# A change to a kernel

A Trainium2 kernel in raw Bass. Each change is traced through the code before it is run; then its result is given, and at the end why.

## The inputs

From the reference program:

~~~python
kernel_name = 'mk_vit_tower_postln_d2_tok_img1024_r4_194d34'
~~~

The reference program's inputs, by name, type and shape:

~~~text
x: float32 [8, 256, 64, 2]
L0_tok_log_dt: float32 [256]
L0_tok_inv_A_real: float32 [256, 64]
L0_tok_A_imag: float32 [256, 64]
L0_tok_B_ri: float32 [256, 64, 2]
L0_attn_Wqkv: float32 [256, 768]
L0_attn_Wout: float32 [256, 256]
L0_attn_head_scales: float32 [8]
L0_attn_head_dirs: float32 [8, 3]
L0_ffn_ln_g: float32 [256]
L0_ffn_ln_b: float32 [256]
L0_ffn_wq: float32 [256, 256]
L0_ffn_wk: float32 [256, 256]
L0_ffn_wv: float32 [256, 256]
L0_ffn_wo: float32 [256, 256]
L0_ffn_gate_w: float32 [8, 256]
L0_ffn_w1: float32 [8, 256, 1024]
L0_ffn_b1: float32 [8, 1024]
L0_ffn_w2: float32 [8, 1024, 256]
L0_ffn_b2: float32 [8, 256]
L1_attn_Wq: float32 [256, 128]
L1_attn_Wk: float32 [256, 128]
L1_attn_Wv: float32 [256, 256]
L1_attn_Wgk1: float32 [256, 16]
L1_attn_Wgk2: float32 [16, 128]
L1_attn_bgk2: float32 [128]
L1_attn_Wg: float32 [256, 256]
L1_attn_Wo: float32 [256, 256]
L1_attn_gw: float32 [64]
L1_ffn_W1: float32 [8, 256, 1024]
L1_ffn_b1: float32 [8, 1024]
L1_ffn_W2: float32 [8, 1024, 256]
L1_ffn_b2: float32 [8, 256]
L1_ffn_Wg: float32 [256, 8]
L1_ffn_bg: float32 [8]
~~~

## The kernel

This version passes the check below. Parts that the changes do not touch are left out, as marked.

~~~python
import numpy as np
from contextlib import ExitStack
import concourse.bass as bass
from concourse import mybir
fp32 = mybir.dt.float32
f32r = mybir.dt.float32r
bf16 = mybir.dt.bfloat16
i32 = mybir.dt.int32
u32 = mybir.dt.uint32
ALU = mybir.AluOpType
ACT = mybir.ActivationFunctionType
AX = mybir.AxisListType
P = 128
B, T, D = 8, 256, 256
# ... lines 15 to 21 left out
    def mark(self, ins):
        self.n += 1
        ins.then_inc(self.sem, 1)
        return ins
    def step(self, ins):
        self.mark(ins)
        self.eng.wait_ge(self.sem, self.n)
# ... lines 29 to 31 left out
class Weights:
    def __init__(self, nc, ctx, whole, io):
        def sb(name, shape):
            return ctx.enter_context(nc.sbuf_tensor(name, shape, fp32))
# ... lines 36 to 71 left out
class Constants:
    PARTS = {"q_hi": (0, 2), "q_lo": (1, 3), "k_hi": (0, 3), "k_lo": (1, 2)}
    N_POOL, N_ONES = 12, 5
    def __init__(self, nc, ctx, whole):
        def sb(name, shape, dt=fp32):
            return ctx.enter_context(nc.sbuf_tensor(name, shape, dt))
        self.in_place, self.ready = whole.enter_context(nc.semaphore("c_in_place")), whole.enter_context(nc.semaphore("c_ready"))
# ... lines 79 to 90 left out
    def by_pool(self, pool, g, ident):
        done = self.in_place
        g.memset(self.onesr[:, :], 1.0).then_inc(done, 1)
        g.tensor_copy(self.identb[:, :], ident[:, :]).then_inc(done, 1)
# ... lines 95 to 102 left out
        g.affine_select(out=self.mask_s[:, :], in_=self.mask_s[:, :], compare_op=ALU.is_ge, fill=NEG,
                        base=0, pattern=[[-1, P]], channel_multiplier=1).then_inc(done, 1)
        g.affine_select(out=self.mask_t[:, :], in_=self.mask_t[:, :], compare_op=ALU.is_ge, fill=NEG,
                        base=0, pattern=[[1, P]], channel_multiplier=-1).then_inc(done, 1)
        g.affine_select(out=self.mask_g[:, :], in_=self.mask_g[:, :], compare_op=ALU.is_ge, fill=0.0,
                        base=0, pattern=[[1, P]], channel_multiplier=-1).then_inc(done, 1)
# ... lines 109 to 142 left out
def s4_tokens(nc, ctx, whole, x, log_dt, inv_a_real, a_imag, b_ri, h0, ident, xs, weights, consts):
    CH, HF, NB, NA = B, T // P, 64, 4
    HP, GT = P, 32
    GROUPS = ((0, 32), (32, 32), (64, 32), (96, 16), (112, 16))
    NG = len(GROUPS)
# ... lines 148 to 152 left out
    def sb(name, shape, dt=fp32):
        return ctx.enter_context(nc.sbuf_tensor(name, shape, dt))
# ... lines 155 to 175 left out
    ps = [ctx.enter_context(nc.psum_tensor(f"s4_ps{i}", [P, 512], fp32)) for i in range(5)]
# ... lines 177 to 180 left out
    def sem(n):
        return whole.enter_context(nc.semaphore(n))
# ... lines 183 to 212 left out
    with nc.Block() as block:
        @block.sync
        def _(sp):
            sp.dma_start(ea[:, 0:HF], log_dt).then_inc(loaded, 16)
            sp.dma_start(ea[:, HF:].rearrange("p (f n) -> p f n", f=HF),
                         inv_a_real.rearrange("(f p) n -> p f n", p=P)).then_inc(loaded, 16)
            sp.dma_start(aim[:, :, :], a_imag.rearrange("(f p) n -> p f n", p=P)).then_inc(loaded, 16)
            sp.dma_start(bin_[:, :, :, :], b_ri.rearrange("(f p) n r -> p f n r", p=P)).then_inc(loaded, 16)
# ... lines 221 to 223 left out
            for dst, src in weights.loads:
                sp.dma_start(dst, src).then_inc(weights.loaded, 16)
            for n in range(HF * NG - 1):
                g, f = n // HF, n % HF
                sp.wait_ge(copied, n + 1)
# ... lines 229 to 233 left out
            for k in range(4):
                sp.wait_ge(stored[k], 16 * J * len(range(k, NG * HF, 4)))
        @block.gpsimd
        def _(pool):
            nc.gpsimd.memset(ident[:, :], 0.0).then_inc(constants, 1)
            pool.wait_ge(constants, 1)
            nc.gpsimd.affine_select(out=ident[:, :], in_=ident[:, :], compare_op=ALU.not_equal, fill=1.0,
                                    base=0, pattern=[[-1, P]], channel_multiplier=1).then_inc(constants, 1)
# ... lines 242 to 264 left out
        def _(dve):
# ... lines 266 to 317 left out
            for g in range(NG):
# ... lines 319 to 321 left out
                for k in range(3, 6):
# ... lines 323 to 325 left out
                    base = [p8[:, i, tok, :] if k == 3 else pg[:, i, :, 0:n] for i in range(2)]
# ... lines 327 to 331 left out
        def _(act):
# ... lines 333 to 336 left out
            for k in range(4):
                act.wait_ge(transposed, k + 1)
                nc.scalar.copy(xT[:, k // 2, k % 2 * 4:k % 2 * 4 + 4, :],
                               ps[k][:, :].rearrange("p (c t) -> p c t", c=4)).then_inc(columns, 1)
# ... lines 341 to 384 left out
        def _(pe):
# ... lines 386 to 405 left out
            for g in range(NG):
# ... lines 407 to 411 left out
                for i in range(ti):
                    for part in range(2):
                        for j in range(J):
                            t = j * ti + i
                            for f in range(HF):
                                rows = slice(64 * f, 64 * f + 64)
                                lhs = csn[g % 2][rows, t] if part else cs[g % 2][rows, 0, t]
                                last = nc.tensor.matmul(
                                    ps_out[f][j * M:(j + 1) * M, i * NB:(i + 1) * NB],
# ... lines 421 to 426 stand in the diff
    def __call__(self, name):
        if name not in self.all:
            self.all[name] = self.ctx.enter_context(self.nc.semaphore(f"{self.prefix}_{name}"))
# ... lines 430 to 451 left out
ST_LAG = 5
# ... lines 453 to 455 left out
REGIONS = 8 * B * T
class Gates:
    E = 8
    DX = D + 4
    ROW, FIRST, SHARE, MORE = range(D, D + 4)
    def __init__(self, nc, ctx, weights_loads, io):
        def sb(name, shape, dt=fp32):
            return ctx.enter_context(nc.sbuf_tensor(name, shape, dt))
        E = self.E
        self.tt_b = sb("tt_b", [P, DC, TOK])
        self.hbx = [sb(f"hb{i}", [P, NTB, self.DX]) for i in range(3)]
        self.lo, self.pr, self.eq, self.oh1, self.oh2, self.both, self.pre = (
            sb(f"g_{n}", [P, NTB, E]) for n in ("lo", "pr", "eq", "oh1", "oh2", "both", "pre"))
        self.counts = sb("g_counts", [P, 2, NTB, E])
        self.run = [sb(f"g_run{i}", [P, E]) for i in range(2)]
        self.m1, self.m2, self.ix, self.dd = (sb(f"g_{n}", [P, NTB]) for n in ("m1", "m2", "ix", "dd"))
# ... lines 472 to 479 left out
        self.kind, self.pair, self.local, self.index = kind, pair, local, index
# ... lines 481 to 485 left out
        self.bb, self.head = local // self.heads, local % self.heads
# ... lines 487 to 490 left out
        self.group = index // 8
# ... lines 492 to 494 left out
        self.first = first
class Plan:
# ... lines 497 to 536 left out
    def __init__(self):
        self.units, self.slots = [], []
        self.base, self.start = {}, {}
        work = {"x": [], "a": [], "b": []}
        for item in self.X_ORDER:
# ... lines 542 to 545 left out
            kind, pair = item
# ... lines 547 to 571 left out
        def after(stage, p, k, then, q, n, way=.1):
# ... lines 573 to 595 left out
    def schedule(self, work, needs):
        tail = {side: [0.0] * len(slots) for side, slots in work.items()}
        moved = True
        while moved:
            moved = False
            for side, slots in work.items():
                for k in reversed(range(len(slots))):
                    pe, dve, act, linked, _ = slots[k]
# ... lines 604 to 611 left out
        at = {side: 0 for side in work}
# ... lines 613 to 616 left out
        while any(at[side] < len(work[side]) for side in work):
# ... lines 618 to 630 left out
            _, side = min((t, side) for begin, t, side in ready if begin <= soon)
# ... lines 632 to 652 left out
        self.followed, at = {}, {side: 0 for side in work}
# ... lines 654 to 657 left out
    def two(self, slot, lag):
        at = slot - lag
# ... lines 660 to 667 left out
class BankUses:
    def __init__(self, tickets):
        self.at, self.freed, self.fills = {}, [], []
        act, dve, fills = ({"a": 0, "b": 0} for _ in range(3))
        for side, _, name, p in tickets:
# ... lines 673 to 695 left out
def main_loop(nc, ctx, whole, io, h0, xs, heads, ident, weights, consts, gates, claim):
    plan = Plan()
    uses = BankUses(plan.tickets)
    def sb(name, shape, dt=fp32, c=ctx):
        return c.enter_context(nc.sbuf_tensor(name, shape, dt))
# ... lines 701 to 705 left out
    gt = gates
# ... lines 707 to 713 left out
    mx = sb("mx", [P, 2, 3, 8])
    mrow = sb("mrow", [P, 2, T], f32r)
# ... lines 716 to 733 left out
    rs = {s: [sb(f"rs{i}_{s}", [P, 16]) for i in range(3)] for s in "ab"}
# ... lines 735 to 745 left out
    scores_ps = ctx.enter_context(nc.psum_tensor("scores_ps", [P, 2, 512], fp32))
    turned_ps = ctx.enter_context(nc.psum_tensor("turned_ps", [P, 2, 512], fp32))
    ps = [scores_ps[:, 0, :], scores_ps[:, 1, :], turned_ps[:, 0, :], turned_ps[:, 1, :]] + \
        [ctx.enter_context(nc.psum_tensor(f"ps{i}", [P, 512], fp32)) for i in range(4, 8)]
    sg = Signals(nc, whole, "m")
    mixture = claim()
# ... lines 752 to 761 left out
    def acted(eng, name, p):
        side, n, _ = uses.done(name, p)
        eng.wait_ge(sg("y_act_" + side), n)
    def added(eng, name, p):
        side, _, n = uses.done(name, p)
# ... lines 767 to 772 left out
    def _(sp):
# ... lines 774 to 778 left out
        def load_w(p, i):
# ... lines 780 to 782 left out
            dst, sem, _ = w_slot(p, i)
# ... lines 784 to 803 left out
        def load_heads(p, bb):
# ... lines 805 to 807 left out
            sp.wait_ge(sg("nat_out"), 192 * p)
            sp.wait_ge(sg("st_full"), half_free(p, bb))
            for w, (dst, which) in enumerate(((q1, "q"), (k1, "k"))):
                for j in range(2):
                    rows = heads[p, w + (w & j)].rearrange("t (a r i) n -> r i (t a) n", a=4, r=4)
                    for r in range(4):
                        at = 32 * r + 16 * j
                        sp.dma_start(dst[at:at + 16, bb, :, :].bitcast(fp32), rows[r, :, :, bb * T:(bb + 1) * T])\
                            .then_inc(sg(f"heads_in{bb}"), 16)
        def x_stream():
            for s in range(len(plan.slots)):
# ... lines 819 to 822 left out
                if s == plan.start["X0", 1] + 7 + AV_LAG:
                    sp.wait_ge(sg("av_done"), plan.base["X0", 1] + 16)
# ... lines 825 to 850 left out
        def y1a(p):
# ... lines 852 to 857 left out
            if more:
                sp.wait_ge(sg("b2_used"), p + 1)
# ... lines 860 to 867 left out
        def y1b(p):
            if p == PAIRS - 1:
                sp.wait_ge(sg("h2"), PAIRS)
                sp.wait_ge(sg("slots"), PAIRS - 1)
# ... lines 872 to 877 left out
        sp.dma_start(b1r[:, :], io["L0_ffn_b1"].rearrange("e (c p) -> (e c) p", p=P)).then_inc(sg("b1_in"), 16)
# ... lines 879 to 881 left out
    def _(pool):
# ... lines 883 to 886 left out
        E = gt.E
# ... lines 888 to 893 left out
        g.memset(gt.run[0][:, :], 0.0).then_inc(sg("gate_constants"), 1)
# ... lines 895 to 907 left out
        def x_stream():
            for s in range(len(plan.slots)):
                us = plan.two(s, 0)
# ... lines 911 to 913 left out
        def scatter(p):
# ... lines 915 to 919 left out
            for tb in range(NTB):
                for k in range(2):
                    g.indirect_dma_start(out=xs[:, :],
                                         out_offset=bass.IndirectOffsetOnAxis(gt.slot[:, p, k, tb:tb + 1], 0),
                                         in_=gt.hbx[p % 3][:, tb, :], in_offset=None).then_inc(sg("scattered"), 16)
        def stream(side):
            for stage, p in plan.ORDER[side]:
                for k in range(len(plan.STAGES[stage])):
                    if stage == "Y1b" and k == 26:
                        scatter(p)
# ... lines 930 to 940 stand in the diff
                    acted(pe, "q1", u.pair)
                    added(pe, "k1", u.pair)
                if not u.causal and u.head == 0 and u.pair == 0:
                    acted(pe, f"ks{u.bb}2", u.pair)
                    added(pe, f"ks{u.bb}3", u.pair)
                elif not u.causal and u.head == 0:
                    pe.wait_ge(sg(f"heads_in{u.bb}"), 16 * 16 * u.pair)
                if u.index:
                    pe.wait_ge(sg("s_max"), u.index // 2)
            if vs:
                if vs[0].index:
                    pe.wait_ge(sg("st_exp"), vs[0].index // 2)
                pe.wait_ge(sg("mrow"), vs[0].group + 1)
# ... lines 954 to 979 left out
        def scores_t(v, kt):
# ... lines 981 to 985 left out
            else:
                mm(bank[:, kt * T:(kt + 1) * T], k1[r, v.bb, v.tile, kt * P:(kt + 1) * P], q1[r, v.bb, v.tile, :],
                   start=kt == 0, stop=False, skip_group_check=True)
        def add_maxima(v):
            r = slice(v.row, v.row + 32)
            bank, rows, which = ps[2 + v.index % 2], mrow[r, v.group % 2, :], pick[r, v.lane, :]
            if v.causal:
                mm(bank[:, 0:T], which, rows, start=False, stop=False, skip_group_check=True)
                mm(bank[:, T:3 * P], which, mrow[r, v.group % 2, P:T], start=False, stop=False, skip_group_check=True)
            else:
                mm(bank[:, :].rearrange("p (k n) -> p k n", k=2), which, rows.unsqueeze(1).to_broadcast([32, 2, T]),
                   start=False, stop=True, skip_group_check=True).then_inc(sg("st_full"), 1)
        def mask_blocks(bank, mask, signal):
            mm(bank[:, :].rearrange("p (b k) -> p b k", b=2)[:, :, 0:P], identb[:, :],
               mask[:, :].unsqueeze(1).to_broadcast([P, 2, P]), start=False, stop=True,
# ... lines 1001 to 1011 stand in the diff
            rows_asked[0] = group + 1
        def values(u):
            k = u.step
            if k:
                pe.wait_ge(sg("acc"), k)
            pe.wait_ge(sg("st_exp"), u.index // 2 + 1)
            if not u.causal:
                pe.wait_ge(sg("padded"), pads[u.group])
            elif u.local == 1:
                acted(pe, "v1", u.pair)
            for kt in range(2):
                for i in range(u.quad):
                    w = plan.units[u.index - u.quad + 1 + i]
# ... lines 1025 to 1033 left out
        def outputs_t(u):
# ... lines 1035 to 1037 left out
            if rows_asked[0]:
                pe.wait_ge(sg("mrow"), rows_asked[0])
# ... lines 1040 to 1061 left out
        def take(name, p):
            n = uses.at[name, p]
            if n >= 2:
                side, act, dve = uses.freed[n - 2]
                if act:
                    pe.wait_ge(sg("y_act_" + side), act)
                if dve:
                    pe.wait_ge(sg("y_dve_" + side), dve)
            return ps[6 + n % 2]
        def evicted(name, p):
            side, act, dve = uses.done(name, p)
            if act:
# ... lines 1074 to 1085 stand in the diff
                for tb in range(NTB):
                    last = tr(bank[:, tb * P:(tb + 1) * P], src[:, tb, c * P:(c + 1) * P], ident[:, :])
                last.then_inc(sg("y_full_" + uses.full(name + "0", p)[0]), 1)
        def features(name, p, w, side, rows=P):
            bank = take(name, p)
            for c in range(DC):
                last = mm(bank[0:rows, :], w[:, c, :], tt[side][:, c, :], start=c == 0, stop=c == DC - 1)
            last.then_inc(sg("y_full_" + uses.full(name, p)[0]), 1)
        def tokens(name, p, w, n, side):
            bank = take(name, p)
            for tb in (2 * n, 2 * n + 1):
                for c in range(DC):
                    last = mm(bank[:, (tb % 2) * D:(tb % 2 + 1) * D], tt[side][:, c, tb * P:(tb + 1) * P], w[:, c, :],
# ... lines 1099 to 1137 left out
                yield
            if p == 0:
                evicted("n3", p)
                yield from spreading(p, 0)
# ... lines 1142 to 1147 stand in the diff
                            for i in range(2):
                                r = slice(32 * (j2 + i), 32 * (j2 + i) + 32)
                                last = mm(banks[i][:, t * T:(t + 1) * T], spread[which + part][r, :],
                                          nat[which + part][r, t, bb * T:(bb + 1) * T], start=part == "_hi",
# ... lines 1152 to 1157 left out
        def y1a(p):
            pe.wait_ge(sg("norm"), plan.norms["X1", p])
# ... lines 1160 to 1165 left out
            for e in range(E_IT):
# ... lines 1167 to 1181 left out
                for bb in range(2):
                    bank = take(f"down{e}{bb}", p)
                    for f in range(FT0):
                        if bb == 0 and f % 2 == 0:
                            evicted(f"up{e}{f // 2}", p)
                        last = mm(bank[:, 0:D], hid[:, e, f, bb * P:(bb + 1) * P], w2[:, f, :], start=f == 0,
# ... lines 1188 to 1191 left out
                    yield
            for _ in range(2):
                yield
        def y1b(p):
# ... lines 1196 to 1205 stand in the diff
            bank = take("z", p)
            evicted("u", p)
            mm(bank[:, :], wt.gwgk2[:, :], u1[:, :], start=True, stop=True).then_inc(sg("y_full_" + side), 1)
            yield
            for tb in range(NTB):
                bank = take(f"vg{tb}", p)
                for c in range(DC):
                    last = mm(bank[:, :], tt[side][:, c, tb * P:(tb + 1) * P], wt.gwvg[:, c, :], start=c == 0, stop=c == DC - 1)
# ... lines 1214 to 1219 left out
            bank = take("kt", p)
            evicted("gk", p)
            for bb in range(2):
                last = tr(bank[:, bb * P:(bb + 1) * P], ks[:, 2 * bb * P:(2 * bb + 1) * P], ident[:, :])
            last.then_inc(sg("y_full_" + side), 1)
# ... lines 1225 to 1231 stand in the diff
                        last = mm(banks[i][:, tb * P:(tb + 1) * P], ks[h * DK:(h + 1) * DK, tb * P:(tb + 1) * P],
                                  qs[h * DK:(h + 1) * DK, tb * P:(tb + 1) * P], start=True, stop=True)
                        if tb == NTB - 1:
                            last.then_inc(sg("y_full_" + side), 1)
                yield
            bank = take("state", p)
            busy_last(p, 1)
            evicted("kt", p)
            for bb in range(2):
                last = mm(bank[:, bb * D:(bb + 1) * D], kT[:, bb, :], vg[:, 2 * bb, :], start=True, stop=True)
# ... lines 1242 to 1244 left out
            for bb in range(2):
                bank = take(f"o{bb}", p)
                for k in range(2):
                    tb = 2 * bb + k
                    if k:
# ... lines 1250 to 1252 left out
                        mm(bank[:, D:], qs[:, tb * P:(tb + 1) * P], sd[:, bb, :], start=True, stop=False,
                           skip_group_check=True)
                    for h in range(NHG):
                        last = mm(bank[:, k * D + h * DV:k * D + (h + 1) * DV], g4[:, h, tb * P:(tb + 1) * P],
                                  vg[:, tb, h * DV:(h + 1) * DV], start=k == 0, stop=True, skip_group_check=True)
                last.then_inc(sg("y_full_" + side), 1)
                yield
# ... lines 1260 to 1265 stand in the diff
                yield
            busy_last(p, 6)
            pe.wait_ge(sg("h3"), p + 1)
            transposes(hb[p % 3], "gx_t", p)
# ... lines 1270 to 1272 left out
            bank = take("gs", p)
            for tb in range(NTB):
                for c in range(DC):
                    last = mm(bank[:, tb * gt.E:(tb + 1) * gt.E], tt[side][:, c, tb * P:(tb + 1) * P], gt.wg[:, c, :],
                              start=c == 0, stop=c == DC - 1)
            last.then_inc(sg("y_full_" + side), 1)
# ... lines 1279 to 1286 stand in the diff
            busy_last(p, 18)
            yield
        def a_stream():
            for stage, p in plan.ORDER["a"]:
                yield from {"Y3": y3, "Y2": y2, "Y2d": y2, "Y2s": y2s, "Y1b": y1b}[stage](p)
        def b_stream():
            for stage, p in plan.ORDER["b"]:
                yield from {"Y1a": y1a, "Y1b": y1b}[stage](p)
# ... lines 1295 to 1300 stand in the diff
    @block.scalar
    def _(act):
        sc = nc.scalar
        def x_stream():
            for s in range(len(plan.slots)):
                u = plan.last(s, MT_LAG)
                if u and u.ends_group:
                    act.wait_ge(sg("mt_full"), u.group + 1)
                    if u.group >= 2:
                        act.wait_ge(sg("st_full"), 8 * (u.group - 1))
                    sc.copy(mrow[:, u.group % 2, :], ps[5][:, T:]).then_inc(sg("mrow"), 1)
                u = plan.last(s, AV_LAG + 1)
                if u and u.ends_quad:
                    act.wait_ge(sg("av_done"), u.index + 1)
                    if u.step >= 2:
                        act.wait_ge(sg("o_full"), u.step - 1)
                    sc.copy(acc[u.step % 2][:, :], ps[4][:, 0:T]).then_inc(sg("acc"), 1)
                vs = plan.two(s, ST_LAG)
                if vs:
                    v = vs[1]
                    act.wait_ge(sg("st_full"), v.index + 1)
                    if v.index >= PT_RING:
                        old = plan.units[v.index - PT_RING]
                        act.wait_ge(sg("av_done"), old.index - old.local % old.quad + old.quad)
                    wide = 3 * P if v.causal else 2 * T
                    sc.activation(pt[v.index // 2 % (PT_RING // 2)][:, :, 0:wide], turned_ps[:, :, 0:wide], ACT.Exp)\
                        .then_inc(sg("st_exp"), 1)
# ... lines 1328 to 1336 left out
        def y3(p):
            turned("h", p, "a")
            yield
            if p >= 2:
                act.wait_ge(sg("st_full"), plan.base["X0", p - 1 - (p == 2)] + 16)
# ... lines 1342 to 1344 left out
            if p >= 2:
                act.wait_ge(sg("av_done"), plan.base["X0", p - 1 - (p == 2)] + 16)
# ... lines 1347 to 1350 left out
        def y2(p):
# ... lines 1352 to 1361 left out
            for n in range(2):
                third = (2 * p + n) % 3
                if 2 * p + n >= 3:
                    q, b = divmod(2 * p + n - 3, 2)
                    act.wait_ge(sg("av_done"), plan.base["X1", q] + 32 * (b + 1))
# ... lines 1367 to 1399 left out
        def zero_rows(q):
            act.dma_start(xs[0:REGIONS, :].rearrange("(e q r) d -> q e r d", e=gt.E, q=PAIRS)[q],
                          xs[REGIONS:REGIONS + B * T // PAIRS, :].unsqueeze(0)
                          .to_broadcast([gt.E, B * T // PAIRS, gt.DX])).then_inc(sg("zeros"), 16)
        def y1b(p):
# ... lines 1405 to 1454 left out
            sc.activation(gt.pr[:, :, :], gt.lo[:, :, :], ACT.Exp).then_inc(sg("g_exps"), 1)
            yield
            act.wait_ge(sg("g_two"), p + 1)
            sc.activation(gt.dd[:, :], gt.m2[:, :], ACT.Exp).then_inc(sg("g_exps"), 1)
# ... lines 1459 to 1472 left out
        sc.copy(b1c[:, :], ps[0][:, 0:8 * FT0]).then_inc(sg("b1_in_place"), 1)
        plan.weave(x_stream(), a_stream(), b_stream())
    @block.vector
    def _(dve):
        v = nc.vector
        led = []
        def maxima(us):
            u, blocks = us[0], 3 if us[0].causal else 2
            dve.wait_ge(sg("s_full"), u.index + 2)
            v.tensor_reduce(mx[:, u.group % 2, 0:blocks, u.n:u.n + 2].rearrange("p b n -> p n b"),
                            scores_ps[:, :, 0:blocks * (P if u.causal else T)]
                            .rearrange("p n (b k) -> p n b k", b=blocks),
                            AX.X, ALU.max, negate=True).then_inc(sg("s_max"), 1)
# ... lines 1486 to 1492 left out
        def x_stream():
            s = Counted(dve, sg("x_steps"))
            def split(u):
                i = u.group % 2
                dve.wait_ge(sg("s_max"), u.index // 2 + 1)
                if u.causal:
                    s.step(v.tensor_tensor(mx[:, i, 1, :], mx[:, i, 1, :], mx[:, i, 2, :], ALU.min))
                if u.group >= 2:
                    dve.wait_ge(sg("mt_full"), u.group - 1)
# ... lines 1502 to 1506 left out
                for b in range(2):
                    rows = mx_hl[:, i, b, :].rearrange("p (g r) -> p r g", g=4)
                    raw = mx[:, i, b, :].rearrange("p (e g) -> p e g", e=2)
                    v.tensor_tensor(rows[:, 1:5:2], raw, rows[:, 0:4:2].bitcast(fp32), ALU.subtract)\
                        .then_inc(sg("mx_split"), 1)
            def normalise(u):
# ... lines 1513 to 1519 left out
                v.tensor_tensor(heads_out[u.kind][:, 2 * u.bb:2 * u.bb + 2, h * u.dim:(h + q) * u.dim]
                                .rearrange("p b (h d) -> p b h d", h=q), o[:, :, :, 0:u.dim],
                                rc[:, 0:2 * q].rearrange("p (b h) -> p b h", b=2).unsqueeze(3)
                                .to_broadcast([P, 2, q, u.dim]), ALU.mult).then_inc(sg("norm"), 1)
            for t in range(len(plan.slots)):
                us = plan.two(t, 0)
# ... lines 1526 to 1569 left out
        def y3(p):
            turned("h", p, "a")
            yield
            if p >= 2:
                dve.wait_ge(sg("st_full"), plan.base["X0", p - 1 - (p == 2)] + 16)
# ... lines 1575 to 1579 left out
        def y2(p):
# ... lines 1581 to 1606 left out
            for n in range(4):
                w, bank = "qk"[n % 2], full(f"n{n}", p)
                acted(dve, f"n{n}", p)
                v.tensor_tensor(nat[w + "_lo"][:, n // 2, :], bank[:, :], nat[w + "_hi"][:, n // 2, :].bitcast(fp32),
                                ALU.subtract).then_inc(sg("y_dve_a"), 1)
# ... lines 1612 to 1743 left out
        def gate(p, side):
            E = gt.E
            shape = [P, NTB, E]
            lo, pr, eq, pre = (z[:, :, :] for z in (gt.lo, gt.pr, gt.eq, gt.pre))
            m1, m2, ix, dd = (z[:, :] for z in (gt.m1, gt.m2, gt.ix, gt.dd))
            rank = gt.rank[:, :].unsqueeze(1).to_broadcast(shape)
            carried = gt.hbx[p % 3]
# ... lines 1751 to 1754 left out
            v.tensor_tensor(lo, full("gs", p)[:, 0:NTB * E].rearrange("p (t e) -> p t e", e=E),
                            gt.bg[:, :].unsqueeze(1).to_broadcast(shape), ALU.add).then_inc(sg("y_dve_" + side), 1)
            added(dve, "gs", p)
            s.step(v.tensor_reduce(m1, lo, AX.X, ALU.max))
            v.tensor_tensor(lo, lo, over(m1), ALU.subtract).then_inc(sg("g_shifted"), 1)
# ... lines 1760 to 1763 left out
            dve.wait_ge(sg("g_exps"), 2 * p + 1)
# ... lines 1765 to 1767 left out
            for m, oh in ((m1, gt.oh1[:, :, :]), (m2, gt.oh2[:, :, :])):
# ... lines 1769 to 1774 left out
                if m is m1:
                    s.mark(v.tensor_scalar(carried[:, :, gt.FIRST], ix, float(E), None, ALU.add))
                s.step(v.tensor_tensor(oh, rank, over(ix), ALU.is_equal))
                if m is m1:
                    s.step(v.scalar_tensor_tensor(gt.pr[:, :, :].rearrange("p t e -> p (t e)"),
                                                  gt.oh1[:, :, :].rearrange("p t e -> p (t e)"), -4.0,
                                                  gt.pr[:, :, :].rearrange("p t e -> p (t e)"), ALU.mult, ALU.add))
# ... lines 1782 to 1787 stand in the diff
            added(dve, "gc", p)
            now, then = gt.run[p % 2][:, :], gt.run[(p + 1) % 2][:, :]
            s.mark(v.tensor_tensor(pre[:, 0], now, gt.region[:, :], ALU.add))
            s.step(v.tensor_tensor(counts[:, 1, 1], counts[:, 1, 0], counts[:, 1, 1], ALU.add))
            s.mark(v.tensor_tensor(pre[:, 1], pre[:, 0], counts[:, 1, 0], ALU.add))
            s.step(v.tensor_tensor(counts[:, 1, 2], counts[:, 1, 1], counts[:, 1, 2], ALU.add))
            s.mark(v.tensor_tensor(pre[:, 2:4], counts[:, 1, 1:3], pre[:, 0:1].to_broadcast([P, 2, E]), ALU.add))
            s.mark(v.tensor_tensor(then, counts[:, 1, 2], counts[:, 1, 3], ALU.add))
            s.sync()
            s.mark(v.tensor_tensor(then, then, now, ALU.add))
            s.step(v.tensor_tensor(pre, pre, counts[:, 0], ALU.add))
            for k, oh in enumerate((gt.oh1[:, :, :], gt.oh2[:, :, :])):
# ... lines 1800 to 1811 stand in the diff
            yield
        def a_stream():
            for stage, p in plan.ORDER["a"]:
                yield from {"Y3": y3, "Y2": y2, "Y2d": y2, "Y2s": y2s, "Y1b": y1b}[stage](p)
# ... lines 1816 to 1821 left out
    return mixture
class Mixture:
    E, F = Gates.E, 1024
    FT = F // P
    XR = 4
    NB = B * T // P
    GRP = 4
    def __init__(self, nc, ctx, whole, io, gates, xs, ys):
        def sb(name, shape, dt=fp32):
            return ctx.enter_context(nc.sbuf_tensor(name, shape, dt))
        E, F, FT = self.E, self.F, self.FT
        self.nc, self.io, self.gates, self.xs, self.ys = nc, io, gates, xs, ys
        self.TILES = TILES = (2 * B * T + E * (P - 1)) // P
        self.ROWS = ys.shape[0] - 2 * B * T
        self.sg = Signals(nc, whole, "x")
        self.tile_no, self.past = sb("x_tile_no", [P, TILES, E]), sb("x_past", [P, TILES, E])
        self.first, self.tef, self.te = sb("x_first", [P, TILES]), sb("x_tef", [P, TILES]), sb("x_te", [1, TILES], i32)
        self.spare, self.source = sb("x_spare", [P, TILES]), sb("x_source", [P, TILES], u32)
# ... lines 1840 to 1842 left out
        self.row, self.shift = sb("x_row", [P, 2], u32), sb("x_shift", [P, self.NB])
        self.stats, self.mv = sb("x_stats", [P, self.NB, 6]), sb("x_mv", [P, self.NB, 2])
        self.rs = [sb(f"x_rs{i}", [P, self.NB]) for i in range(3)]
        self.b1r, self.b1c = sb("x_b1r", [E * FT, P]), sb("x_b1c", [P, E * FT])
        self.b2b = sb("x_b2b", [P, E, D])
        self.xt, self.xtT = sb("x_xt", [P, self.XR, gates.DX]), sb("x_xtT", [P, 2, DC, P])
        self.w1s = sb("x_w1s", [P, 2, DC, F])
        with ExitStack() as late:
            self.pair = late.enter_context(nc.sbuf_tensor("x_pair", [P, self.NB, 2, D], fp32))
# ... lines 1852 to 1855 left out
    def load_experts(self, sp):
        sp.dma_start(self.b1r[:, :], self.io["L1_ffn_b1"].rearrange("e (c p) -> (e c) p", p=P)).then_inc(self.sg("b1_in"), 16)
        sp.dma_start(self.b2b[:, :, :], self.io["L1_ffn_b2"].partition_broadcast(P)).then_inc(self.sg("b2_in"), 16)
# ... lines 1859 to 1868 left out
    def tables(self, dve, v, s, total):
        E, TILES = self.E, self.TILES
        cnt, cnti, first, tef = self.cnt[:, :], self.cnti[:, :], self.first[:, :], self.tef[:, :]
# ... lines 1872 to 1883 left out
        wide = [P, TILES, E - 1]
        s.step(v.tensor_tensor(past, a[:, 0:E - 1].unsqueeze(1).to_broadcast(wide), self.tile_no[:, :, 0:E - 1], ALU.is_le))
        s.mark(v.tensor_reduce(tef, past, AX.X, ALU.add))
        s.step(v.tensor_tensor(past, past, cnt[:, 0:E - 1].unsqueeze(1).to_broadcast(wide), ALU.mult))
        s.step(v.tensor_reduce(first, past, AX.X, ALU.add))
        v.tensor_copy(self.te[:, :], self.tef[0:1, :]).then_inc(self.sg("te"), 1)
        s.step(v.tensor_scalar(first, first, -float(P), -2.0, ALU.mult, ALU.add))
# ... lines 1891 to 1901 stand in the diff
    b1r, b1c, b2b, te, tef, row, rs = mx.b1r, mx.b1c, mx.b2b, mx.te, mx.tef, mx.row, mx.rs
    other, share, own, rowf, shift, stats, mv = mx.other, mx.share, mx.own, mx.rowf, mx.shift, mx.stats, mx.mv
    ps = [ctx.enter_context(nc.psum_tensor(f"x_ps{i}", [P, 512], fp32)) for i in range(8)]
    with nc.Block() as block:
        @block.sync
        def _(sp):
            sp.wait_ge(sg("y_out0"), 16 * ((TILES + 1) // 2))
            sp.wait_ge(sg("y_out1"), 16 * (TILES // 2))
            for g in range(NG):
                rows = ys[mx.ROWS + 2 * g * GRP * P:mx.ROWS + 2 * (g + 1) * GRP * P]
# ... lines 1912 to 1937 stand in the diff
        @block.tensor
        def _(pe):
            mm, tr = nc.tensor.matmul, nc.tensor.transpose
            def rows_t(i):
                pe.wait_ge(sg(f"xt_in{i % XR}"), 16 * (i // XR + 1))
                if i >= 2:
                    pe.wait_ge(sg("xtT"), i - 1)
                for c in range(DC):
                    last = tr(ps[6 + i % 2][:, c * P:(c + 1) * P], xt[:, i % XR, c * P:(c + 1) * P], ident[:, :])
                last.then_inc(sg("xt_full"), 1)
            pe.wait_ge(sg("b1_in"), 16)
            tr(ps[7][:, 0:E * FT], b1r[:, :], ident[0:E * FT, 0:E * FT]).then_inc(sg("b1_full"), 1)
# ... lines 1950 to 1983 left out
        def _(act):
            sc = nc.scalar
            act.wait_ge(sg("b1_full"), 1)
            sc.copy(b1c[:, :], ps[7][:, 0:E * FT]).then_inc(sg("b1"), 1)
            def rows_in(i):
                act.wait_ge(sg("xt_full"), i + 1)
# ... lines 1990 to 1996 left out
            for i in range(TILES):
                if i + 1 < TILES:
# ... lines 1999 to 2002 left out
                for f in range(FT):
                    if f % KH == 0:
                        act.wait_ge(sg("up_full"), 2 * i + f // KH + 1)
                    sc.activation(hT[:, i % 2, f, :], ps[2 * (i % 2) + f // KH][:, f % KH * P:(f % KH + 1) * P], ACT.Relu,
# ... lines 2007 to 2013 stand in the diff
        def _(dve):
            v = nc.vector
            s = Counted(dve, sg("dve_steps"))
            dve.wait_ge(sg("te"), 1)
            def take_w1(i):
# ... lines 2019 to 2023 left out
                v.tensor_copy(w1s[:, i % 2], w1[:, bass.ds(expert, 1)].rearrange("p o c f -> p (o c) f"))\
                    .then_inc(sg("w1_now"), 1)
            def destination(i):
                mine = xt[:, i % XR]
                dve.wait_ge(sg(f"xt_in{i % XR}"), 16 * (i // XR + 1))
# ... lines 2029 to 2052 left out
            for first, last in PARTS:
                for g in range(first, last):
                    blocks = range(g * GRP, (g + 1) * GRP)
                    dve.wait_ge(sg(f"pair_in{g}"), 16)
                    for tb in blocks:
                        s.mark(v.tensor_tensor(pair[:, tb, 0, :], pair[:, tb, 0, :], pair[:, tb, 1, :], ALU.add))
                    s.sync()
                    for tb in blocks:
                        s.mark(v.bn_stats(stats[:, tb, :], pair[:, tb, 0, :]))
                s.sync()
                for tb in range(first * GRP, last * GRP):
                    s.mark(v.bn_aggr(mv[:, tb, :], stats[:, tb, :]))
                s.sync()
                part = slice(first * GRP, last * GRP)
                x_, y_, a_ = (r[:, part] for r in rs)
                s.step(v.tensor_scalar(x_, mv[:, part, 1], LN_EPS, None, ALU.add))
# ... lines 2069 to 2074 stand in the diff
    TOP, E = 2, Gates.E
    slots = ((TOP * B * T + E * (P - 1)) // P) * P
    surplus = slots - TOP * B * T
    xs = nc.dram_tensor("x_slots", (REGIONS + surplus, Gates.DX), fp32).ap()
    ys = nc.dram_tensor("y_rows", (2 + slots + TOP * B * T, D), fp32).ap()
    with ExitStack() as whole:
        ident = whole.enter_context(nc.sbuf_tensor("ident", [P, P], fp32))
# ... lines 2082 to 2094 left out
        mixture = main_loop(nc, buffers, whole, io, h0, xs, heads, ident, weights, consts, gates, claim)
# ... lines 2096 to 2098 left out
def kernel(**inputs):
# ... lines 2100 to 2103 left out
    for name, value in inputs.items():
# ... lines 2105 to 2110 left out
        io[name] = nc.dram_tensor(f"in_{name}", a.shape, mybir.dt.from_np(a.dtype), kind="ExternalInput").ap()
# ... lines 2112 to 2114 left out
~~~

## The check

Each version is built for the chip and then run in the instruction-level simulator with its race detector on. The run must end, and the outputs must be finite and agree with the reference within bounds. A version can fail by a data race, a semaphore race, a deadlock, NaN or inf, wrong values, a read of memory that it has not written, or a refusal by the build. The simulator fills memory that was never written with NaN and refuses most reads of bytes that still belong to an earlier tile.

## Change 1, to the kernel above

~~~diff
--- before.py
+++ after.py
@@ -421,6 +421,9 @@
                                     lhs.rearrange("p c a -> p (c a)"), pw[g % 2][rows, part, t, :],
                                     start=part == 0, stop=part == 1)
                 last.then_inc(banks_full, 1)
+            for _ in range(2):
+                nc.tensor.matmul(ps[0][:, :].rearrange("p (a b) -> p a b", a=4), ident[:, :],
+                                 ident[:, :].unsqueeze(1).to_broadcast([P, 4, P]), start=True, stop=True)
 class Signals:
     def __init__(self, nc, ctx, prefix):
         self.nc, self.ctx, self.prefix, self.all = nc, ctx, prefix, {}
@@ -930,11 +933,28 @@
                     yield
         plan.weave(x_stream(), stream("a"), stream("b"))
         pool.wait_ge(sg("scattered"), 16 * 8 * PAIRS)
+        pool.wait_ge(mixture.sg("sources"), 1)
+        for i in range(mixture.XR - 1):
+            mixture.fetch(g, i)
     @block.tensor
     def _(pe):
         mm, tr = nc.tensor.matmul, nc.tensor.transpose
+        SLOT_FILLS = {1: 2, 2: 2, 31: 3, 33: 3, 45: 2, 47: 1, 49: 2, 85: 2, 91: 2, 127: 2, 129: 2, 133: 3, 151: 2}
+        STAGE_FILLS = {("h2", 0): 2, ("u", 0): 2, ("at", 0): 1, ("p2", 0): 2, ("gc", 0): 1, ("at", 1): 1, ("gc", 1): 2,
+                       ("h2", 2): 2, ("at", 2): 1}
+        def busy(bank, n, blocks=4):
+            for _ in range(n):
+                mm(bank[:, 0:blocks * P].rearrange("p (a b) -> p a b", a=blocks), ident[:, :],
+                   ident[:, :].unsqueeze(1).to_broadcast([P, blocks, P]), start=True, stop=True, skip_group_check=True)
+        def slot_fill(n):
+            if n:
+                if rows_asked[0]:
+                    pe.wait_ge(sg("mrow"), rows_asked[0])
+                busy(ps[5][:, T:], n, 2)
         def x_slot(s):
             us, vs = plan.two(s, 0), plan.two(s, ST_LAG)
+            if us:
+                slot_fill(SLOT_FILLS.get(us[0].index // 2, 0))
             if us:
                 u = us[0]
                 if u.causal and u.local == 0:
@@ -1001,11 +1021,13 @@
                skip_group_check=True).then_inc(sg(signal), 1)
         norms_asked, rows_asked = [0], [0]
         def maxima_t(group):
-            pe.wait_ge(sg("mx_split"), 2 * group + 2)
             if norms_asked[0]:
                 pe.wait_ge(sg("norm"), norms_asked[0])
             if rows_asked[0]:
                 pe.wait_ge(sg("mrow"), rows_asked[0])
+            if group == plan.units[-1].group:
+                busy(ps[5][:, T:], 2, 2)
+            pe.wait_ge(sg("mx_split"), 2 * group + 2)
             for qb in range(2):
                 last = tr(ps[5][:, T + qb * P:T + (qb + 1) * P], mx_hl[:, group % 2, qb, :].bitcast(fp32), ident[:, :])
             last.then_inc(sg("mt_full"), 1)
@@ -1074,12 +1096,11 @@
                 pe.wait_ge(sg("y_act_" + side), act)
             if dve:
                 pe.wait_ge(sg("y_dve_" + side), dve)
-        def busy(bank, n):
-            for _ in range(n):
-                mm(bank[:, :].rearrange("p (a b) -> p a b", a=4), ident[:, :], ident[:, :].unsqueeze(1).to_broadcast([P, 4, P]), start=True, stop=True)
         def busy_last(p, n):
             if p == PAIRS - 1:
                 busy(ps[0], n)
+        def fill(place, p, bank):
+            busy(bank, STAGE_FILLS.get((place, p), 0))
         def transposes(src, name, p):
             for c in range(DC):
                 bank = take(f"{name}{c}", p)
@@ -1142,6 +1163,9 @@
         def spreading(p, bb):
             for j2 in (0, 2):
                 for which in "qk":
+                    if bb == 0:
+                        pe.wait_ge(sg("s_max"), plan.base["X1", 0] // 2)
+                        busy(ps[0], 1)
                     banks = [take(f"{which}s{bb}{j2 + i}", p) for i in range(2)]
                     for t in range(2):
                         for part in ("_hi", "_lo"):
@@ -1196,10 +1220,12 @@
             side, g4, qs, ks, vg = linear(p)
             u1 = qs[0:16, :]
             busy_last(p, 5)
+            fill("h2", p, take("h2_t0", p))
             pe.wait_ge(sg("h2"), p + 1)
             transposes(hb[p % 3], "h2_t", p)
             yield
             evicted("h2_t0", p)
+            fill("u", p, take("u", p))
             evicted("h2_t1", p)
             features("u", p, wt.gwgk1, side, 16)
             yield
@@ -1225,7 +1251,10 @@
             yield
             for h2 in range(NHG // 2):
                 busy_last(p, h2)
-                banks = [take(f"at{2 * h2}", p), take(f"at{2 * h2 + 1}", p)]
+                first = take(f"at{2 * h2}", p)
+                if h2 == 0:
+                    fill("at", p, first)
+                banks = [first, take(f"at{2 * h2 + 1}", p)]
                 for tb in range(NTB):
                     for i in range(2):
                         h = 2 * h2 + i
@@ -1260,6 +1289,7 @@
             for _ in range(3):
                 yield
             busy_last(p, 8)
+            fill("p2", p, take("p2_t0", p))
             pe.wait_ge(sg("g_o"), p + 1)
             yield from project(p, "p2", ob, wt.gwo, side)
             for _ in range(2):
@@ -1279,8 +1309,9 @@
             yield
             yield
             busy_last(p, 4)
+            bank = take("gc", p)
+            fill("gc", p, bank)
             pe.wait_ge(sg("g_both"), p + 1)
-            bank = take("gc", p)
             flat, n = gt.both[:, :, :].rearrange("p t e -> p (t e)"), NTB * gt.E
             mm(bank[:, 0:n], mask_g[:, :], flat, start=True, stop=True)
             mm(bank[:, n:2 * n], onesr[:, 0:P], flat, start=True, stop=True).then_inc(sg("y_full_" + side), 1)
@@ -1295,6 +1326,7 @@
         pe.wait_ge(cn.ready, 1)
         pe.wait_ge(cn.in_place, cn.N_POOL)
         pe.wait_ge(cn.ones_col, cn.N_ONES)
+        busy(ps[0], 3)
         pe.wait_ge(sg("b1_in"), 16)
         tr(ps[0][:, 0:8 * FT0], b1r[:, :], ident[0:8 * FT0, 0:8 * FT0]).then_inc(sg("b1_full"), 1)
         plan.weave(x_stream(), a_stream(), b_stream())
@@ -1782,6 +1814,12 @@
             v.tensor_tensor(gt.both[:, :, :], gt.oh1[:, :, :], gt.oh2[:, :, :], ALU.add).then_inc(sg("g_both"), 1)
             v.tensor_tensor(m2, m2, m1, ALU.subtract).then_inc(sg("g_two"), 1)
             yield
+            dve.wait_ge(sg("g_exps"), 2 * p + 2)
+            s.step(v.tensor_scalar(m1, dd, 1.0, None, ALU.add))
+            s.step(v.reciprocal(m1, m1))
+            s.step(v.tensor_tensor(dd, dd, m1, ALU.mult))
+            s.mark(v.tensor_copy(carried[:, :, gt.SHARE], m1))
+            s.step(v.tensor_tensor(carried[:, :, gt.MORE], dd, m1, ALU.subtract))
             counts = gt.counts[:, :, :, :]
             v.tensor_copy(counts.rearrange("p i t e -> p (i t e)"), full("gc", p)[:, 0:2 * NTB * E])\
                 .then_inc(sg("y_dve_" + side), 1)
@@ -1800,12 +1838,6 @@
                 s.step(v.tensor_tensor(oh, oh, pre, ALU.mult))
                 s.step(v.tensor_reduce(gt.slotf[:, k, :], oh, AX.X, ALU.add))
             s.step(v.tensor_copy(gt.slot[:, p], gt.slotf[:, :, :]))
-            dve.wait_ge(sg("g_exps"), 2 * p + 2)
-            s.step(v.tensor_scalar(m1, dd, 1.0, None, ALU.add))
-            s.step(v.reciprocal(m1, m1))
-            s.step(v.tensor_tensor(dd, dd, m1, ALU.mult))
-            s.mark(v.tensor_copy(carried[:, :, gt.SHARE], m1))
-            s.step(v.tensor_tensor(carried[:, :, gt.MORE], dd, m1, ALU.subtract))
             dve.sem_inc(sg("slots"), 1)
             if p == PAIRS - 1:
                 mixture.tables(dve, v, s, then)
@@ -1891,11 +1923,15 @@
         s.step(v.tensor_tensor(first, first, self.spare[:, :], ALU.add))
         s.step(v.scalar_tensor_tensor(first, tef, float(B * T), first, ALU.mult, ALU.add))
         v.tensor_copy(self.source[:, :], first).then_inc(self.sg("sources"), 1)
+    def fetch(self, g, i):
+        g.indirect_dma_start(out=self.xt[:, i % self.XR, :], out_offset=None, in_=self.xs[:, :],
+                             in_offset=bass.IndirectOffsetOnAxis(self.source[:, i:i + 1], 0))\
+            .then_inc(self.sg(f"xt_in{i % self.XR}"), 16)
 def expert_mixture(nc, ctx, io, mixture, out, ident):
     mx = mixture
     E, FT, XR, TILES, GRP = mx.E, mx.FT, mx.XR, mx.TILES, mx.GRP
     KH, NG = FT // 2, mx.NB // GRP
-    PARTS = ((0, NG - 1), (NG - 1, NG))
+    PARTS, HELP = ((0, NG - 1), (NG - 1, NG)), 2
     gt, sg, xs, ys = mx.gates, mx.sg, mx.xs, mx.ys
     ROW, FIRST, SHARE, MORE = gt.ROW, gt.FIRST, gt.SHARE, gt.MORE
     w1, w2, w1s, xt, xtT, hT, y, pair = mx.w1, mx.w2, mx.w1s, mx.xt, mx.xtT, mx.hT, mx.y, mx.pair
@@ -1912,26 +1948,22 @@
                 sp.dma_start(pair[:, g * GRP:(g + 1) * GRP], rows.rearrange("(b p k) d -> p b k d", p=P, k=2))\
                     .then_inc(sg(f"pair_in{g}"), 16)
             for g in range(NG):
-                sp.wait_ge(sg("normed"), GRP * (g + 1))
+                sp.wait_ge(sg("normed"), min(GRP * (g + 1), mx.NB - HELP))
+                if g == NG - 1:
+                    sp.wait_ge(sg("normed_too"), HELP)
                 sp.dma_start(out[2 * g:2 * g + 2].rearrange("b (k p) d -> p (b k) d", p=P),
                              pair[:, g * GRP:(g + 1) * GRP, 1, :]).then_inc(sg("stored"), 16)
             sp.wait_ge(sg("stored"), 16 * NG)
         @block.gpsimd
         def _(pool):
             g = nc.gpsimd
-            pool.wait_ge(sg("sources"), 1)
-            def fetch(i):
-                if i >= XR:
-                    pool.wait_ge(sg("xt_full"), i - XR + 1)
-                    pool.wait_ge(sg("y"), i - XR + 1)
-                g.indirect_dma_start(out=xt[:, i % XR, :], out_offset=None, in_=xs[:, :],
-                                     in_offset=bass.IndirectOffsetOnAxis(mx.source[:, i:i + 1], 0))\
-                    .then_inc(sg(f"xt_in{i % XR}"), 16)
-            for i in range(XR - 1):
-                fetch(i)
             for i in range(TILES):
-                if i + XR - 1 < TILES:
-                    fetch(i + XR - 1)
+                j = i + XR - 1
+                if j < TILES:
+                    if j >= XR:
+                        pool.wait_ge(sg("xt_full"), j - XR + 1)
+                        pool.wait_ge(sg("y"), j - XR + 1)
+                    mx.fetch(g, j)
                 pool.wait_ge(sg("y"), i + 1)
                 g.indirect_dma_start(out=ys[:, :], out_offset=bass.IndirectOffsetOnAxis(row[:, i % 2:i % 2 + 1], 0),
                                      in_=y[:, i % 2, :], in_offset=None).then_inc(sg(f"y_out{i % 2}"), 16)
@@ -2007,7 +2039,7 @@
                                   bias=b1c[:, bass.ds(expert * FT + f, 1)]).then_inc(sg("hT"), 1)
             for n, (first, last) in enumerate(PARTS):
                 act.wait_ge(sg("roots"), n + 1)
-                for tb in range(first * GRP, last * GRP):
+                for tb in range(first * GRP, min(last * GRP, mx.NB - HELP)):
                     sc.activation(pair[:, tb, 1, :], pair[:, tb, 0, :], ACT.Identity, bias=shift[:, tb:tb + 1],
                                   scale=rs[1][:, tb:tb + 1]).then_inc(sg("normed"), 1)
         @block.vector
@@ -2069,6 +2101,9 @@
                 rsqrt_steps(s, v, x_, y_, a_)
                 s.step(v.scalar_tensor_tensor(shift[:, part], mv[:, part, 0], -1.0, y_, ALU.mult, ALU.mult))
                 dve.sem_inc(sg("roots"), 1)
+            for tb in range(mx.NB - HELP, mx.NB):
+                v.tensor_scalar(pair[:, tb, 1, :], pair[:, tb, 0, :], rs[1][:, tb:tb + 1], shift[:, tb:tb + 1],
+                                ALU.mult, ALU.add).then_inc(sg("normed_too"), 1)
 def two_layers(nc, io, out):
     h0 = nc.dram_tensor("h0", (T, B, D), fp32).ap()
     heads = nc.dram_tensor("heads", (PAIRS, 3, 2, 2 * P, TOK), fp32).ap()
~~~

### Trace

1. Hunks in the diff's order.
 a. s4 PE: two filler matmuls into all of `ps[0]` (`s4_ps0`) after the group loop.
 b. Main-loop Pool: wait on `sources`, then fetch tiles 0..2 into `xt` (`xt_in0..2`).
 c. Main PE: `busy` moves up with `skip_group_check=True`; `slot_fill` writes `ps[5][:, T:]` at the head of listed slots.
 d. `maxima_t`: the `mx_split` wait moves down; filler into `ps[5][:, T:]` for the last group.
 e. `fill` helper added.
 f. `spreading`, `bb == 0`: wait on `s_max`, then `busy(ps[0], 1)`.
 g. `y1b`: fills into taken banks `h2_t0`, `u`, `at0`, `p2_t0`, `gc` (`ps[6]`, `ps[7]`).
 h. `busy(ps[0], 3)` before the `b1r` transpose.
 i. `gate`: the SHARE/MORE block moves earlier.
 j. `Mixture.fetch` added; the mixture Pool loop loses its first fetches and the `sources` wait.
 k. `HELP = 2`: DVE normalises blocks 14 and 15; new semaphore `normed_too`.

2. Hunk a. Does ScalarE still read `ps[0]`? The copy `nc.scalar.copy(xT[...], ps[k]...)` feeds `columns`, and the group matmuls depend on values built from `xT`. That read is long finished if PE waits on that chain. Whether `ps_out[f]` includes `ps[0]` is in left-out lines. The verdict does not rest on them.

3. Hunk c, shapes. `busy(ps[5][:, T:], n, 2)` slices `[:, 0:256]` of a 256-column view, so it writes columns 256..511 of bank 5, fp32, within one bank. The operand is legal.

4. Hunk c, who else uses `ps[5][:, T:]`. The writer is `maxima_t`: `tr(ps[5][:, T + qb * P:...])`, then `mt_full`, then `rows_asked[0] = group + 1`. The reader is ScalarE: `sc.copy(mrow[:, u.group % 2, :], ps[5][:, T:]).then_inc(sg("mrow"), 1)`. `slot_fill` waits `mrow >= rows_asked[0]`. After `maxima_t(3)`, `rows_asked` is 4 and the wait covers the copy of group 3. The right half is closed against this reader.

5. Hunk c, the rest of bank 5. `ps[5]` is `[P, 512]` fp32, one 2 KiB bank, and the filler writes all four quadrants. The Trainium skill, PSUM — Partial Sum Buffer, states that two engines on one bank and quadrant collide even at disjoint columns. Does another engine read bank 5? The existing writer of the same columns, `maxima_t`, carries two waits besides `mx_split` before its transposes: `norm >= norms_asked[0]` and `mrow >= rows_asked[0]`. `norm` is incremented by DVE's `normalise`, which reads `o[:, :, :, 0:u.dim]`. The transposes of `maxima_t` read only `mx_hl` and `ident` and write only bank 5. `normalise` writes `heads_out` and reads `o` and `rc`. The only thing the two can share is bank 5. The other direction matches: `outputs_t` waits `mrow >= rows_asked[0]`, which only makes sense if it writes the bank that ScalarE copies from. So `outputs_t` writes `ps[5][:, 0:T]` and DVE reads it in `normalise`. The lines that bind `o` are left out, but the printed waits give this pairing.

6. Does `slot_fill` wait for that DVE read? Its body is `pe.wait_ge(sg("mrow"), rows_asked[0])` and `busy(...)`, with no wait on `norm`. Fills at pair indices 1 and 2 come before any `outputs_t`, since values lag by `ST_LAG = 5` and more. The later indices are 31, 33, 45, 47, 49, 85, 91, 127, 129, 133 and 151. With 8 units to a group, a group spans 4 slots and `maxima_t` runs once in 4 slots. `outputs_t` runs once per quad, so every 2 slots for a quad of 4. After `outputs_t` in slot s, the next PE wait on `norm` is in the next `outputs_t` or `maxima_t`. A fill at the head of slot s+1 or s+2 precedes both within its slot.

7. Could another wait order the fill after `normalise`? The waits in `x_slot`, such as `pe.wait_ge(sg("s_max"), u.index // 2)`, stand after `slot_fill` in the same slot. At index pair 33, the newest `s_max` wait PE has passed is the one from pair 32, value 32, which covers DVE's maxima of pair 31. A `normalise` issued on DVE before that maxima is covered, given the in-order DVE queue. A `normalise` that follows an `outputs_t` issued in slot 31 or 32 cannot stand before maxima 31 unless DVE handles it in that very slot. All the late indices are odd, and neighbours such as 31/33, 45/47/49 and 127/129 differ by 2, so they fall on different phases of the 4-slot group. An `outputs_t` lies one or two slots before some of them with no `maxima_t` between. The exact lags are in left-out lines. If DVE issued that `normalise` before the maxima that PE's newest `s_max` wait covers, the chain through `s_max` would close it. The printed lines do not show that. The exposure stands as a PE write to bank 5 against a DVE read of bank 5.

8. Accumulation bits. `start=True` clears bank 5's bits. The transposes into it overwrite and do not accumulate, so no sum is lost.

9. Hunk d. The filler follows both the `norm` and `mrow` waits, and the transposes still follow `mx_split`. This one is ordered.

10. Hunk f. `ps[0]` is `scores_ps[:, 0, :]`, read by DVE `maxima`, which increments `s_max` once per pair of units. The wait is `plan.base["X1", 0] // 2` for every p. This covers all maxima before unit `base["X1", 0]`. The printed call is `spreading(p, 0)` under `p == 0`, whose results X1 of pair 0 needs, so those scores come later. If `X_ORDER` places every earlier unit before this point on PE, the wait covers the last read. The plan and the other call sites are left out; a call with larger p and `bb == 0` would race with maxima or overwrite scores.

11. Hunk g. Each fill follows `take`, which waits for the users of the bank two tickets earlier. A repeated `take` repeats the same waits. The real writes use `start=True` or are transposes. In `gc`, `take` only moves ahead of `g_both`. The acquired DVE counts come from earlier tickets, so no cycle forms.

12. Hunk h. `ps[0]` has no reader in this block before `b1_full`, and the transpose follows the filler on PE in order.

13. Hunk i. `g_exps >= 2p + 2` covers the `dd` exponential, which waited on `g_two`, so `m2 - m1` finished before `m1` is overwritten. ScalarE needs only `g_two`, issued just before. The `slots` increment follows `s.step` on the `slot` copy, which waits for all marks. Closed.

14. Hunks b and j. The fetch follows `scattered >= 16 * 8 * PAIRS` and `sources`, which DVE raises in `tables`. The mixture loop fetches j = 3 at i = 0 without waits, j = 4 after `xt_full >= 1` and `y >= 1`, as before. Whether `xt` overlaps main-loop buffers through `claim` is left out.

15. Hunk k. NB = 16, NG = 4. ScalarE covers blocks 0..11, then 12..13, so `normed` ends at 14. SP waits 4, 8, 12, 14, then `normed_too >= 2`. DVE reads `shift` after its `s.step`, and `rs[1]` after `rsqrt_steps`. The counts agree.

16. Weighing. The strongest finding is steps 5 to 7: `slot_fill` writes bank 5 with the `mrow` wait but without the `norm` wait that the other writer of those columns carries. It arises in the main loop from pair 31 on. The risks in steps 2, 10 and 14 rest on unseen lines and rank below it. The forecast is a PSUM bank race between the filler matmul and DVE's `normalise` read, with a real chance that a chain through `s_max` closes it.

Verdict before the run: it fails with a data race (chance of passing: 42 in 100).

### Result

The version failed with a data race.

~~~text
PsumBankConflict: PSUM bank conflict (core 0): PE WRITE(ps5) and the earlier DVE READ(ps5) both use PSUM bank 5, partitions 0-31, and nothing orders them: the earlier instruction is DVE instruction #367 and engine PE is only synchronized with DVE instructions through #366.
Prior Instruction I-9262 : DVE Reciprocal wait:S[m_o_full]>=19 out=[dt.float32@rc_set:[[8, 128], [1, 8]]] in=[dt.float32@ps5_set+8:[[512, 128], [32, 8]]]  update:S[m_x_steps]++1
Current Instruction I-2795 :  PE Matmult wait:S[m_mrow]>=7 out=[dt.float32@ps5_set+256:[[512, 128], [1, 256]]] in=[dt.float32@ident_set:[[128, 128], [0, 2], [1, 128]], dt.float32@ident_set:[[128, 128], [1, 128]]] start_tensor_calc=True stop_tensor_calc=True tile_size=(128, 128) tile_position=(0, 0) 
~~~

## Trying a fix

Steps 5 to 7 found this. The DVE Reciprocal reading `ps5_set+8` after `m_o_full>=19` is #367. PE's filler, waiting only `m_mrow>=7`, is synchronized through #366. `slot_fill` needs the `norm` wait that `maxima_t` carries; placed there, it serves every listed slot.

~~~diff
--- before.py
+++ after.py
@@ -949,4 +949,6 @@
         def slot_fill(n):
             if n:
+                if norms_asked[0]:
+                    pe.wait_ge(sg("norm"), norms_asked[0])
                 if rows_asked[0]:
                     pe.wait_ge(sg("mrow"), rows_asked[0])
~~~

The multiply that raises `norm` is in order behind the Reciprocal, so the wait likely covers both DVE reads of bank 5 before any filler. The risk is a deadlock: the wait stands before the slot's own scores, and a DVE `normalise` queued behind those maxima could not run. Synchronization reaching #366, just before #367, argues against that at this fill. Later slots, and the fill in `spreading`, rest on left-out lines. Chance of passing: 85 in 100.

The patched version passed the check.

The pass confirms that the `norm` wait orders each slot filler that ran behind the DVE reads of bank 5, and that no deadlock follows; the patched version was not run on a chip. The patch cures the fault and keeps every filler. It gives up the overlap of a slot filler with the `normalise` it now awaits. That `norm` follows the Reciprocal, and the value that `norms_asked` holds at each fill, rested on left-out lines. The `spreading` fill was not tested alone.

## Why change 1 failed

The Trainium skill, PSUM — Partial Sum Buffer, gives the deciding rule: two engines on one bank and quadrant must be ordered, whatever columns they touch. Before the change, the printed writer of these columns was `maxima_t`, and its `pe.wait_ge(sg("norm"), norms_asked[0])` kept its transposes behind DVE's reads.

On a chip, the skill page states that such an overlap raises `PSUM_COLLISION` and mostly gives the reader wrong data; not run.

The trace in hindsight. Step 5 and the main finding of step 6 decided it: the `norm` wait in `maxima_t` revealed a DVE reader of bank 5, and `slot_fill` lacked that wait. Step 6 was wrong that the next PE wait on `norm` must stand in `outputs_t` or `maxima_t`: `y1a` on PE, which `plan.weave` runs among the slots, also has `pe.wait_ge(sg("norm"), plan.norms["X1", p])`. The message shows that no such wait covered the reported read.

Step 5 inferred the pairing without the lines that bind `o`. It quoted the multiply, while the message names the Reciprocal into `rc`. Step 7's doubt is settled for the reported fill: no chain through `s_max` covers that read.

Steps 2, 10 and 14 rested on left-out lines. The patched version keeps their code, and the bank 5 filler of step 9, and the checker finds no fault there. That settles nothing about the chip.

To carry over. When a filler matmul is aimed at any columns of a PSUM bank, list every engine that reads or writes any column of that bank in the same quadrants. Compare the filler's waits with all the waits carried by the existing writer of those columns.
